# A change to a kernel

A Trainium2 kernel in raw Bass. Each change is traced through the code before it is run; then its result is given, and at the end why.

## The inputs

From the reference program:

~~~python
kernel_name = 'mk_decoder_preln_d4_seqx_r8_a0a6e4'
~~~

The reference program's inputs, by name, type and shape:

~~~text
x: float32 [16, 128, 128]
ctx_1024: float32 [16, 128, 128]
fside_SxS2_0: float32 [128, 128]
L0_attn_W_attn: float32 [128, 384]
L0_attn_W_proj: float32 [128, 128]
L0_xattn_ifgate_w: float32 [16, 384]
L0_xattn_ifgate_b: float32 [16]
L0_xattn_outnorm_w: float32 [128]
L0_ffn_w_gate: float32 [128, 8]
L0_ffn_w_noise: float32 [128, 8]
L0_ffn_Wd: float32 [8, 128, 64]
L0_ffn_bd: float32 [8, 64]
L0_ffn_Wu: float32 [8, 64, 128]
L0_ffn_bu: float32 [8, 128]
L1_attn_rotation_params: float32 [16, 8]
L1_attn_entangle_params: float32 [16, 8]
L1_xattn_ln_g: float32 [128]
L1_xattn_ln_b: float32 [128]
L1_xattn_cln_g: float32 [128]
L1_xattn_cln_b: float32 [128]
L1_xattn_Wq: float32 [128, 1024]
L1_xattn_Wkv: float32 [128, 128]
L1_xattn_Wo: float32 [1024, 128]
L1_xattn_Wff1: float32 [128, 1024]
L1_xattn_Wff2: float32 [512, 128]
L1_ffn_W1: float32 [512, 128]
L1_ffn_b1: float32 [512]
L1_ffn_W2: float32 [128, 512]
L1_ffn_b2: float32 [128]
L1_ffn_scale: float32 []
L2_attn_W_in: float32 [128, 512]
L2_attn_conv_w: float32 [256, 1, 4]
L2_attn_conv_b: float32 [256]
L2_attn_W_x: float32 [256, 96]
L2_attn_W_dt: float32 [64, 256]
L2_attn_b_dt: float32 [256]
L2_attn_A_log: float32 [256, 16]
L2_attn_D_param: float32 [256]
L2_attn_W_out: float32 [256, 128]
L2_xattn_W_q: float32 [128, 1024]
L2_xattn_W_k: float32 [128, 1024]
L2_xattn_W_v: float32 [128, 1024]
L2_xattn_W_out: float32 [1024, 128]
L2_xattn_b_out: float32 [128]
L2_ffn_w_gate: float32 [352, 128]
L2_ffn_w_up: float32 [352, 128]
L2_ffn_w_down: float32 [128, 352]
L3_attn_Wq: float32 [128, 512]
L3_attn_bq: float32 [512]
L3_attn_Wk: float32 [128, 512]
L3_attn_bk: float32 [512]
L3_attn_Wv: float32 [128, 512]
L3_attn_bv: float32 [512]
L3_attn_Wo: float32 [512, 128]
L3_attn_bo: float32 [128]
L3_attn_alpha: float32 [8, 64]
L3_attn_aug_param: float32 [1, 8, 64]
L3_attn_ln_scale: float32 [128]
L3_attn_ln_bias: float32 [128]
L3_xattn_w: float32 [1, 1, 128]
L3_xattn_u: float32 [1, 1, 128]
L3_ffn_gate_w: float32 [14, 128]
L3_ffn_w1: float32 [14, 128, 256]
L3_ffn_b1: float32 [14, 256]
L3_ffn_w2: float32 [14, 256, 128]
L3_ffn_b2: float32 [14, 128]
~~~

## The kernel

This version passes the check below. Parts that the changes do not touch are left out, as marked.

~~~python
from contextlib import ExitStack
import numpy as np
import concourse.bass as bass
from concourse import mybir
from concourse.alu_op_type import AluOpType as ALU
F32 = mybir.dt.float32
BF16 = mybir.dt.bfloat16
U32 = mybir.dt.uint32
I32 = mybir.dt.int32
ACT = mybir.ActivationFunctionType
AX = mybir.AxisListType
P = 128
NB = 16
D = 128
QUAD = 4
NQ = NB // QUAD
TOK = NB * P
QT = QUAD * P
# ... lines 19 to 50 left out
    _, lo, hi = spans(group)[0][name]
# ... lines 52 to 69 left out
class Scope:
    def __init__(self, nc, G, tag):
        self.nc, self.G, self.tag, self.stack, self.sems = nc, G, tag, ExitStack(), []
# ... lines 73 to 78 left out
    def sb(self, name, shape, dt=F32):
        return self.stack.enter_context(self.nc.sbuf_tensor(f"{self.tag}_{name}", shape, dt))
    def sem(self, name):
        handle = self.nc.alloc_semaphore(f"{self.tag}_{name}")
        self.sems.append(handle)
        return handle
# ... lines 85 to 95 left out
    def __init__(self, eng, sem, base=0):
        self.eng, self.sem, self.base, self.n = eng, sem, base, 0
# ... lines 98 to 119 left out
        link = Link(dve, own, (HALF + 6) * half)
# ... lines 121 to 143 left out
        link = Link(pool, own_pool, 5 * half)
# ... lines 145 to 151 left out
def variances(nc, dve, own, done, G, bs, eps, twice, link=None):
    st, both, apart, spread = (G.st[:, bs], *(G.spread[:, n, bs] for n in range(3)))
    link = link or Link(dve, own)
# ... lines 155 to 169 left out
    link = Link(pool, own)
# ... lines 171 to 176 left out
def normal(ops, G, b):
    return ops.tensor_scalar(G.xn[:, b, :], G.x[:, b, :], G.mean[:, b:b + 1], G.rs[:, b:b + 1], ALU.subtract, ALU.mult)
def keep_clock(nc, G, bank, n):
    for _ in range(n):
        nc.tensor.matmul(G.ps[:, bank, :], G.ident_bf[:], G.mask_kq_bf[:].unsqueeze(1).broadcast_to([P, 4, P]), start=True, stop=True)
class Ahead:
    def __init__(self, nc, G, s, first=NB - QUAD, twice=False, eps=1e-5):
        self.nc, self.G, self.first, self.twice, self.eps = nc, G, first, twice, eps
# ... lines 185 to 187 left out
        G.begun = self
# ... lines 189 to 212 left out
        self.nc, self.G, self.first, self.applied, self.twice, self.eps = nc, G, begun.first, begun.applied, begun.twice, begun.eps
# ... lines 214 to 236 left out
    def __init__(self, nc, G, s, weights, banks, gT=None, bT=None):
        self.nc, self.G, self.weights, self.banks, self.gT, self.bT = nc, G, weights, banks, gT, bT
        self.spent, G.spent = G.spent, []
        for handle in G.cleared:
            nc.release_semaphore(handle)
        G.cleared = []
        begun, G.begun = G.begun, None
# ... lines 244 to 251 left out
        nc, G = self.nc, self.G
# ... lines 253 to 259 left out
        nc, G = self.nc, self.G
# ... lines 261 to 268 left out
def layernorm(nc, G, tag, weights, src=None, outT=None, eps=1e-5, gT=None, bT=None, also=None, also_act=None,
              also_pool=None, also_pe=None, fetch=None, more=(), twice=False):
# ... lines 271 to 273 left out
        src, begun, G.begun = (lambda b: G.x[:, b, :]), G.begun, None
    first, G.started = not G.started, True
    spent, G.spent = G.spent, []
    for handle in G.cleared:
        nc.release_semaphore(handle)
    G.cleared = []
# ... lines 280 to 365 left out
def wide_attention(nc, G, cfg, gT=None, bT=None):
# ... lines 367 to 372 left out
    with Scope(nc, G, cfg.tag) as s:
# ... lines 374 to 406 left out
        for D in range(STEPS + 3):
            order += [("out", finished(D))] if finished(D) is not None else []
            order += due(D, 0) + due(D, 1)
        place = {entry: m for m, entry in enumerate(order)}
        made = {entry: n + 1 for n, entry in enumerate(e for e in order if e[0] != "out")}
        per = {kind: sum(name[0] == kind or name == "kv" and kind in "kv" for name in names) for kind in "qkv"}
        rank = {name: sum(other[0] == name[0] for other in names[:names.index(name)]) for name in names}
# ... lines 414 to 547 left out
        def _(act):
# ... lines 549 to 553 left out
            def exponentials(D, n):
                act.wait_ge(maxed, 2 * D + n + 1)
                after(act, turned, 2 * (D - 2) + n + 1)
                after(act, inverted, 2 * (D - 2) + n + 1)
                for g in range(HALF):
                    values = (biased[:, D % 2, n, :] if cfg.bias else S_of(D, n))[:, g * P:(g + 1) * P]
                    ins = nc.scalar.activation(probs[:, D % 2, n, g, :], values, ACT.Exp, bias=neg_max[:, D % 2, n, g:g + 1],
                                               accum_out=row_sum[:, D % 2, n, g:g + 1])
                ins.then_inc(exped, 1)
# ... lines 563 to 679 left out
def narrow_attention(nc, G, tag, w=None, q_scale=None, prepare=None):
# ... lines 681 to 688 left out
    first, G.started = not G.started, True
# ... lines 690 to 980 left out
        self.nc, self.G, self.w = nc, G, G.w["l3_rwkv"]
# ... lines 982 to 996 left out
        nc, G = self.nc, self.G
# ... lines 998 to 1003 left out
        quad = slice(t // 4 * QUAD, (t // 4 + 1) * QUAD)
# ... lines 1005 to 1013 left out
        link = Link(pool, self.zeroed)
# ... lines 1015 to 1020 left out
        nc, G = self.nc, self.G
# ... lines 1022 to 1065 left out
        quad = slice(q * QUAD, (q + 1) * QUAD)
# ... lines 1067 to 1069 left out
        quad = slice(q * QUAD, (q + 1) * QUAD)
# ... lines 1071 to 1091 left out
    LAST = NQ - 1
# ... lines 1093 to 1171 left out
        self.nc, self.G, self.w = nc, G, G.w["l2_mamba"]
# ... lines 1173 to 1184 left out
        nc, G = self.nc, self.G
# ... lines 1186 to 1188 left out
        nc, G, TAPS = self.nc, self.G, self.TAPS
# ... lines 1190 to 1195 left out
        nc, G = self.nc, self.G
# ... lines 1197 to 1200 left out
        nc, G, w, NS = self.nc, self.G, self.w, self.NS
# ... lines 1202 to 1210 left out
        link = Link(dve, self.own)
# ... lines 1212 to 1217 left out
        nc, G = self.nc, self.G
# ... lines 1219 to 1230 left out
def l1_ffn(nc, G, kept):
# ... lines 1232 to 1234 left out
    with Scope(nc, G, "l1_ffn") as s:
# ... lines 1236 to 1242 left out
        placed, biased, prepared, near_set, even_set, rows_made, rows_set, h_made, gelued, z_made, z_set, out_made, added = (
            s.sem(n) for n in ("placed", "biased", "prepared", "near_set", "even_set", "rows_made", "rows_set", "h_made", "gelued",
                               "z_made", "z_set", "out_made", "added"))
# ... lines 1246 to 1423 left out
def l2_xattn(nc, G):
    w = G.w["l2_xattn"]
    with Scope(nc, G, "l2_xattn_in") as s:
        bias = s.sb("bias", [P, 16, P])
        own = s.sem("own")
# ... lines 1429 to 1438 left out
def top_two(nc, dve, own, G, logits, top8, work, gates, n, nb=NB, link=None):
    link = link or Link(dve, own)
# ... lines 1441 to 1444 left out
    same, rank, more, keep = (work[:, j, :, :] for j in range(4))
# ... lines 1446 to 1460 left out
def l0_mlstm_and_moe(nc, G):
# ... lines 1462 to 1467 left out
    PAIRS = NB // 2
    with Scope(nc, G, "l0_mlstm") as s:
# ... lines 1470 to 1491 left out
        (prepared, gates_made, gates_set, logs_set, own, own_pool, rows_set, floor_set, cols_turned,
         cols_set, spread, high_set, high_taken, split_set, q_ready, e_made, s_made, exped, multiplied, summed, o_copied,
         o_turned, o_read, squared, ms_set, rrms_set, evened, added, half_set) = (s.sem(n) for n in (
# ... lines 1495 to 1512 left out
        (n_ready, n_scaled, n_normed, n_turned, n_stored, rated, less_set, less_exped, picked_set, gates_turned, gates_stored,
         m_blank, split3, made, relued, m_multiplied, out_made, m_added, c_normed, c_turned, c_stored) = (s.sem(n) for n in (
# ... lines 1515 to 1547 left out
        quad = lambda q: slice(q * QUAD, (q + 1) * QUAD)
        block = s.block()
        @block.tensor
        def _(pe):
# ... lines 1552 to 1582 left out
            for n, row in enumerate((a_row, neg_m)):
                for q in range(NQ):
                    picked = thrice[:, q, :, :].rearrange("p n k -> p (n k)")
# ... lines 1586 to 1633 left out
            def turn_tokens(q):
                pe.wait_ge(n_normed, QUAD * (q + 1))
                pe.wait_ge(gates_stored, q)
                for j in range(QUAD):
                    mm = nc.tensor.transpose(G.ps[:, N_BANK, j * P:(j + 1) * P], G.xn[:, q * QUAD + j, :], G.c["ident"])
                mm.then_inc(n_turned, 1)
            def rate(q):
                pe.wait_ge(n_stored, q + 1)
                pe.wait_ge(less_set, q)
                for j in range(QUAD):
                    mm = nc.tensor.matmul(l_at(q)[:, j * E:(j + 1) * E], G.xnT[:, q * QUAD + j, :], wm["wg"], start=True, stop=True)
                mm.then_inc(rated, 1)
            def turn_gates(q):
                pe.wait_ge(picked_set, q + 1)
                if q == 0:
                    pe.wait_ge(multiplied, NB)
                for j in range(QUAD):
                    mm = nc.tensor.matmul(G.ps[0:3 * E, N_BANK, j * P:(j + 1) * P], gates3[:, j, :, :].rearrange("p n e -> p (n e)"),
                                          G.ident_bf[:], start=True, stop=True)
                mm.then_inc(gates_turned, 1)
# ... lines 1654 to 1708 left out
        def _(act):
# ... lines 1710 to 1737 left out
            def take_tokens(q):
                act.wait_ge(n_turned, q)
                nc.scalar.copy(G.xnT[:, quad(q), :], heads4(G.ps[:, N_BANK, :])).then_inc(n_stored, 1)
# ... lines 1741 to 1749 left out
            def exponentials(q):
                act.wait_ge(less_set, q + 1)
                nc.scalar.activation(weight[:], less[:], ACT.Exp).then_inc(less_exped, 1)
            def take_gates(q):
                act.wait_ge(gates_turned, q + 1)
                act.wait_ge(m_blank, 1)
                after(act, out_made, q - 1)
                nc.scalar.copy(gatesT3[0:3 * E, q % 2, :], G.ps[0:3 * E, N_BANK, :]).then_inc(gates_stored, 1)
# ... lines 1758 to 1785 left out
        def _(dve):
# ... lines 1787 to 1829 left out
            def normals(q):
                dve.wait_ge(n_scaled, q + 1)
                for b in range(NB)[quad(q)]:
                    normal(nc.vector, G, b).then_inc(n_normed, 1)
# ... lines 1834 to 1941 left out
        def _(pool):
# ... lines 1943 to 1958 left out
            for pair in range(PAIRS):
# ... lines 1960 to 1968 left out
                nc.gpsimd.tensor_tensor(flat, flat, gain[:].unsqueeze(1).broadcast_to([P, 2, D]), ALU.mult).then_inc(evened, 1)
# ... lines 1970 to 1974 left out
def l2_mamba(nc, G, kept):
# ... lines 1976 to 1980 left out
    LAST = NQ * NS - 1
# ... lines 1982 to 1987 left out
    with Scope(nc, G, "l2_mamba") as s:
# ... lines 1989 to 2001 left out
        (zeroed, conv_made, xt_set, xc_set, z_made, zt_set, z_set,
         bc_raw, xd_made, xd_copied, high_set, high_taken, bc_set, dt_made, tanh_set, own, dtx0_set, dtx1_set,
         b_made, b_copied, c_made, c_copied, dA0_set, dA1_set, dBx0_set, dBx1_dve, dBx1_pool, h0_set, h1_set, hc0_set, hc1_set,
         sum0, sum1, skipped, y_set, out_made, added) = (s.sem(n) for n in (
# ... lines 2006 to 2385 left out
    link(v.tensor_reduce(scale, src, AX.X, ALU.max, apply_absolute_value=True))
# ... lines 2387 to 2394 left out
def l2_ffn_and_l3(nc, G):
    wf, w, we = G.w["l2_ffn"], G.w["l3_attn"], G.w["l3_moe"]
    I, IC = 352, [(0, 128), (128, 128), (256, 96)]
    H, DH, CH = 8, 64, 4
    E, EC = 14, 2
    LAST = NQ - 1
    with Scope(nc, G, "l23") as s:
# ... lines 2402 to 2417 left out
        large = s.sb("large", [P, 3 * CH * QT])
        q_sb, qk = (large[:, n * CH * QT:(n + 1) * CH * QT].rearrange("p (c t) -> p c t", c=CH) for n in range(2))
        keep = large[:, 2 * CH * QT:3 * CH * QT].rearrange("p (c b t) -> p c b t", c=CH, b=QUAD)
# ... lines 2421 to 2444 left out
        FIXED, MORE, X = 14, 7, EC * P + EC * D + EC
        TILES, GROUPS, PAIRS = FIXED + MORE, 6, 11
        rows = large[:, 0:2 * TILES * D].rearrange("p (n t d) -> p n t d", n=2, d=D)
        rowsT = s.sb("rowsT", [P, 2, QT])
# ... lines 2449 to 2454 stand in the diff
        place_of, past = s.sb("place_of", [P, QUAD, E]), s.sb("past", [P, QUAD, E])
# ... lines 2456 to 2458 left out
        weight = s.sb("weight", [P, NQ, 2, QUAD])
        places, place_f = s.sb("places", [P, NQ, 2, QUAD], I32), s.sb("place_f", [P, 2, QUAD])
        sorted_in = [nc.dram_tensor(f"sorted_in_{q}", (TILES * P, D), F32, kind="Internal").ap() for q in range(NQ)]
        sorted_out = [nc.dram_tensor(f"sorted_out_{q}", (TILES * P, D), F32, kind="Internal").ap() for q in range(NQ)]
        (empty, picked, ranked, placed, owners_set, scattered, chosen_loaded, rows_up, rows_copied, y_copied, results_stored,
         fetched_set) = (s.sem(n) for n in (
             "empty", "picked", "ranked", "placed", "owners_set", "scattered", "chosen_loaded", "rows_up", "rows_copied", "y_copied",
             "results_stored", "fetched_set"))
        rows_loaded = [s.sem(f"rows_loaded_{k}") for k in range(2)]
        (x_evened, x_rounded, x_turned, x_copied, gu_made, gated, h_made, h_evened, h_rounded, h_turned, h_copied, f_made,
         f_added, rows_turned, w_turned, w_copied) = (s.sem(n) for n in (
             "x_evened", "x_rounded", "x_turned", "x_copied", "gu_made", "gated", "h_made", "h_evened", "h_rounded",
             "h_turned", "h_copied", "f_made", "f_added", "rows_turned", "w_turned",
             "w_copied"))
        (t_ready, t_scaled, t_normed0, t_normed1, t_turned, t_copied) = (
            s.sem(n) for n in ("t_ready", "t_scaled", "t_normed0", "t_normed1", "t_turned", "t_copied"))
        (own, blank, dec_set, q_made, q_set, qk_set, s_made, s_copied, s_turned, shifted, exped, p_set, p_turned, p_copied,
         v_made, p_made, v_set, fed_set, aug_set, prod_set, o_set, out_made, out_copied, keep_set, var_ready, rstd, applied, added) = (s.sem(n) for n in (
             "own", "blank", "dec_set", "q_made", "q_set", "qk_set", "s_made", "s_copied", "s_turned", "shifted", "exped", "p_set",
             "p_turned", "p_copied", "v_made", "p_made", "v_set", "fed_set", "aug_set", "prod_set", "o_set", "out_made",
             "out_copied", "keep_set", "var_ready", "rstd", "applied", "added"))
        (pool_own, r_ready, r_scaled, shift_set, r_set, r_added, m_ready, m_scaled, m_normed) = (
            s.sem(n) for n in ("pool_own", "r_ready", "r_scaled", "shift_set", "r_set", "r_added",
                               "m_ready", "m_scaled", "m_normed"))
        (m_turned, m_copied, rated, less_max, e_exped, gates_set, gates_turned, gates_copied, h1_made, gelued, y_made, summed,
         bias_made, biased, finished, stored) = (s.sem(n) for n in (
             "m_turned", "m_copied", "rated", "less_max", "e_exped", "gates_set", "gates_turned", "gates_copied", "h1_made",
             "gelued", "y_made", "summed", "bias_made", "biased", "finished", "stored"))
        G.stored = True
# ... lines 2488 to 2490 left out
        LOADS, STORES = ((0, 4), (4, 12), (12, TILES)), ((0, 8), (8, 16), (16, TILES))
        tiles_in = lambda g: range(QUAD * g, min(QUAD * (g + 1), TILES))
        tiles_of_pair = lambda p: range(2 * p, min(2 * p + 2, TILES))
# ... lines 2494 to 2502 left out
        by_tiles = lambda a: a.rearrange("(t p) d -> p t d", p=P)
        block = s.block()
        quad = lambda q: slice(q * QUAD, (q + 1) * QUAD)
# ... lines 2506 to 2509 left out
        def _(sp):
            every = G.aps["l3_moe"][:, E:E + E * X]
            def load_rows(q):
                sp.wait_ge(scattered, 16 * 2 * QUAD * (q + 1))
                after(sp, rows_up, GROUPS * (q - 1))
# ... lines 2515 to 2517 left out
                for lo, hi in LOADS:
                    sp.dma_start(rows[:, q % 2, lo:hi, :], by_tiles(sorted_in[q])[:, lo:hi, :]).then_inc(rows_loaded[lo > 0], 16)
            def load_chosen(q):
                sp.wait_ge(owners_set, q + 1)
# ... lines 2522 to 2524 left out
                for m in range(MORE):
                    e = sp.snap(numbers[m], min_val=0, max_val=E - 1)
                    sp.dma_start(chosen[:, m, :], every[:, bass.ds(e * X, X)]).then_inc(chosen_loaded, 16)
            def store_results(q, part):
                lo, hi = STORES[part]
                sp.wait_ge(y_copied, GROUPS * q + (hi + QUAD - 1) // QUAD)
                sp.dma_start(by_tiles(sorted_out[q])[:, lo:hi, :], results[:, lo:hi, :]).then_inc(results_stored, 16)
            def store(q):
                sp.wait_ge(finished, q + 1)
                sp.dma_start(G.out[:, quad(q), :], G.x[:, quad(q), :]).then_inc(stored, 16)
# ... lines 2535 to 2541 stand in the diff
                store_results(q, 0)
# ... lines 2543 to 2553 left out
        def _(pe):
# ... lines 2555 to 2600 left out
            def project(q, j):
                pe.wait_ge(o_set, CH * (q + 1))
                if j == 0:
# ... lines 2604 to 2607 left out
                    nc.tensor.matmul(G.ps[:, O_BANK[q], :], G.c["ones_row"], w["bo"].unsqueeze(1).broadcast_to([1, QUAD, D]), start=True,
# ... lines 2609 to 2633 left out
            def attend(q):
# ... lines 2635 to 2642 left out
                for c in range(CH):
                    pe.wait_ge(qk_set, CH * q + c + 1)
                    mm = nc.tensor.matmul(G.ps[0:H, S_BANK, :], w["heads"][:, c * H:(c + 1) * H], qk[:, c, :], start=c == 0,
# ... lines 2646 to 2651 stand in the diff
                                          G.c["ident"][0:H, 0:H], start=True, stop=True)
                mm.then_inc(s_turned, 1)
# ... lines 2654 to 2662 stand in the diff
                                          G.ident_bf[:], start=True, stop=True)
                mm.then_inc(p_turned, 1)
                pe.wait_ge(p_copied, q + 1)
                for c in range(CH):
# ... lines 2667 to 2670 left out
                        v(c)
# ... lines 2672 to 2678 stand in the diff
                    gate_up(q + 2, 3)
            def turn_tokens(q):
                pe.wait_ge(m_normed, QUAD * (q + 1))
                after(pe, gates_copied, q)
                for j in range(QUAD):
                    mm = nc.tensor.transpose(G.ps[:, M_BANK, j * P:(j + 1) * P], G.xn[:, q * QUAD + j, :], G.c["ident"])
                mm.then_inc(m_turned, 1)
            def rate(q):
                pe.wait_ge(m_copied, q + 1)
                after(pe, less_max, q)
                after(pe, biased, q // 2 * 2)
                if q == 0:
                    pe.wait_ge(G.loaded["l3_moe"], 16)
                for j in range(QUAD):
                    mm = nc.tensor.matmul(G.ps[:, B_BANK, j * E:(j + 1) * E], G.xnT[:, q * QUAD + j, :], we["gate"], start=True, stop=True)
                mm.then_inc(rated, 1)
            def turn_gates(q):
                pe.wait_ge(gates_set, q + 1)
                pe.wait_ge(placed, q + 1)
                for j in range(QUAD):
                    mm = nc.tensor.transpose(G.ps[0:E, M_BANK, j * P:(j + 1) * P], gates[:, j, :], G.c["ident"])
                mm.then_inc(gates_turned, 1)
            def add_biases(q):
                pe.wait_ge(gates_copied, q + 1)
                pe.wait_ge(less_max, q // 2 * 2 + 2)
                after(pe, biased, q)
                for j in range(QUAD):
                    mm = nc.tensor.matmul(G.ps[:, B_BANK, j * P:(j + 1) * P], gates_one[:, j, :], we["b2"], start=True, stop=True)
                mm.then_inc(bias_made, 1)
            def rank(q):
                pe.wait_ge(picked, q + 1)
                pe.wait_ge(m_copied, q + 1)
                if q == 0:
                    pe.wait_ge(blank, 6)
                flat = picks[:].rearrange("p b e -> p (b e)")
                nc.tensor.matmul(G.ps[:, M_BANK, 0:QUAD * E], upto[:], flat, start=True, stop=False, skip_group_check=True)
                for j in range(QUAD - 1):
                    later = QUAD - 1 - j
                    nc.tensor.matmul(G.ps[:, M_BANK, (j + 1) * E:QUAD * E].rearrange("p (b e) -> p b e", e=E), all_ones[:],
                                     picks[:, j, :].unsqueeze(1).broadcast_to([P, later, E]),
                                     start=False, stop=j == QUAD - 2, skip_group_check=True)
                for j in range(QUAD):
                    mm = nc.tensor.matmul(G.ps[:, M_BANK, QUAD * E:QUAD * E + E], all_ones[:], picks[:, j, :], start=j == 0,
                                          stop=j == QUAD - 1, skip_group_check=True)
                mm.then_inc(ranked, 1)
            def turn_rows(gg):
                q, g = gg // GROUPS, gg % GROUPS
                pe.wait_ge(rows_loaded[g > 0], 16 * (1 if g == 0 else 2) * (q + 1))
# ... lines 2727 to 2731 left out
                mm.then_inc(rows_up, 1)
            def first(n):
                gg, p = group_of(n), n % PAIRS
                pe.wait_ge(rows_copied, gg + 1)
# ... lines 2736 to 2738 left out
                for j, t in enumerate(tiles_of_pair(p)):
                    if t >= FIXED:
                        pe.wait_ge(chosen_loaded, 16 * MORE * (n // PAIRS + 1))
# ... lines 2742 to 2745 left out
            def second(n):
                gg, p = group_of(n), n % PAIRS
                pe.wait_ge(gelued, n + 1)
                if first_pair(gg) == n:
                    after(pe, y_copied, gg - 1)
# ... lines 2751 to 2770 left out
            for q in range(NQ):
# ... lines 2772 to 2778 stand in the diff
            add_biases(0)
# ... lines 2780 to 2785 left out
            rank(1)
            turn_gates(1)
            for n in range(PAIRS * NQ):
                second(n)
                if n + 3 in begun_at:
# ... lines 2791 to 2806 stand in the diff
                act.wait_ge(x_turned, f + 1)
# ... lines 2808 to 2833 left out
            def receptance(q):
                act.wait_ge(shift_set, q + 1)
                after(act, r_added, q)
# ... lines 2837 to 2839 left out
                ins.then_inc(r_set, 1)
            def attend(q):
# ... lines 2842 to 2844 left out
                    nc.scalar.activation(aug[:, c, :], q_sb[:, c, :], ACT.Sigmoid, scale=w["aug"][:, c:c + 1]).then_inc(aug_set, 1)
# ... lines 2846 to 2859 stand in the diff
# ... lines 2860 to 2863 left out
# ... lines 2864 to 2871 stand in the diff
# ... lines 2872 to 2874 left out
            def take_tokens(q):
                act.wait_ge(m_turned, q + 1)
                nc.scalar.copy(G.xnT[:, quad(q), :], heads4(G.ps[:, M_BANK, :])).then_inc(m_copied, 1)
            def exponentials(q):
                act.wait_ge(less_max, q + 1)
                nc.scalar.activation(scores[:], logits[:], ACT.Exp).then_inc(e_exped, 1)
            def take_gates(q):
                act.wait_ge(gates_turned, q + 1)
                after(act, bias_made, q)
                nc.scalar.copy(gates_one[:].rearrange("p b t -> p (b t)"), G.ps[0:E, M_BANK, :]).then_inc(gates_copied, 1)
# ... lines 2885 to 2899 left out
            for q in range(NQ):
                act.wait_ge(rows_turned, q + 1)
                nc.scalar.copy(G.wkv_rows[:, quad(q), :], heads4(G.ps[:, q, :]))
# ... lines 2903 to 2907 left out
# ... lines 2908 to 2914 stand in the diff
# ... lines 2915 to 2917 left out
            take_gates(0)
            take_tokens(1)
            act.wait_ge(G.loaded["l3_moe"], 16)
            exponentials(1)
            for n in range(PAIRS * NQ):
                gelu(n)
                if n == 1:
                    take_out(LAST)
# ... lines 2926 to 2939 stand in the diff
            def constants():
                dve.wait_ge(dec_set, 1)
                dve.wait_ge(blank, 6)
# ... lines 2943 to 2999 left out
            def normals(q):
                dve.wait_ge(t_scaled, q + 1)
                for b in range(NB)[quad(q)][0:2]:
                    normal(nc.vector, G, b).then_inc(t_normed0, 1)
# ... lines 3004 to 3025 left out
            def attended_spreads(q):
                dve.wait_ge(added, q + 1)
                spreads(q, r_ready)
            def received_spreads(q):
                dve.wait_ge(r_added, q + 1)
                spreads(q, m_ready)
# ... lines 3032 to 3059 left out
            def below_max(q):
                dve.wait_ge(rated, q + 1)
                by_row = G.ps[:, B_BANK, 0:QUAD * E].rearrange("p (b e) -> p b e", e=E)
                link(nc.vector.tensor_reduce(total[:], by_row, AX.X, ALU.max))
                nc.vector.tensor_tensor(logits[:], by_row, along(total[:], [P, QUAD, E]), ALU.subtract).then_inc(less_max, 1)
            def best_two(q):
# ... lines 3066 to 3071 left out
                after(dve, ranked, q)
                nc.vector.tensor_copy(picks[:], gates[:]).then_inc(picked, 1)
# ... lines 3074 to 3085 left out
            def weights_of(q):
                link(nc.vector.tensor_tensor(product[:], which[:], gates[:].unsqueeze(1).broadcast_to([P, 2, QUAD, E]), ALU.mult))
                link(nc.vector.tensor_reduce(weight[:, q, :, :], product[:], AX.X, ALU.add))
            def place(q):
                dve.wait_ge(ranked, q + 1)
                upto_here = G.ps[:, M_BANK, 0:QUAD * E].rearrange("p (b e) -> p b e", e=E)
                in_all = G.ps[:, M_BANK, QUAD * E:QUAD * E + E]
                rowwise = lambda a, n: a.unsqueeze(1).broadcast_to([P, n, E])
                link(nc.vector.tensor_tensor(spill[:], along(in_all, [P, E, 3]), we["over"].unsqueeze(1).broadcast_to([P, E, 3]), ALU.is_gt))
                link(nc.vector.tensor_reduce(tiles_of[:], spill[:], AX.X, ALU.add))
                link(nc.vector.tensor_tensor_scan(ends[:], G.ones[:, 0:E], tiles_of[:], 0.0, ALU.mult, ALU.add))
                link(nc.vector.tensor_tensor(jumps[:], ends[:], tiles_of[:], ALU.subtract))
                link(nc.vector.scalar_tensor_tensor(jumps[:], jumps[:], float(P), we["jump"], ALU.mult, ALU.add))
                link.note(nc.vector.scalar_tensor_tensor(past[:], upto_here, float(P), rowwise(jumps[:], QUAD), ALU.is_gt, ALU.mult))
                link(nc.vector.tensor_tensor(place_of[:], upto_here, rowwise(we["first_row"], QUAD), ALU.add))
                link(nc.vector.tensor_tensor(place_of[:], place_of[:], past[:], ALU.add))
                link(nc.vector.tensor_tensor(product[:], which[:], place_of[:].unsqueeze(1).broadcast_to([P, 2, QUAD, E]), ALU.mult))
                link(nc.vector.tensor_reduce(place_f[:], product[:], AX.X, ALU.add))
                nc.vector.tensor_copy(places[:, q, :, :], place_f[:]).then_inc(placed, 1)
# ... lines 3105 to 3110 stand in the diff
                    normal(nc.vector, G, b).then_inc(m_normed, 1)
            def copy_rows(gg):
                dve.wait_ge(rows_up, gg + 1)
# ... lines 3114 to 3116 left out
                nc.vector.tensor_copy(rowsT[:, gg % 2, 0:n], G.ps[:, R_BANK[gg % 2], 0:n]).then_inc(rows_copied, 1)
            def copy_y(gg):
                q, tiles = gg // GROUPS, tiles_in(gg % GROUPS)
                dve.wait_ge(y_made, last_pair(gg) + 1)
                after(dve, results_stored, 16 * len(STORES) * q)
                n = len(tiles)
                nc.vector.tensor_copy(results[:, tiles[0]:tiles[0] + n, :].rearrange("p t d -> p (t d)"),
                                      G.ps[:, Y_BANK[gg % 2], 0:n * P]).then_inc(y_copied, 1)
            def take_biases(q):
                dve.wait_ge(bias_made, q + 1)
                after(dve, scattered, 16 * 2 * QUAD * (q + 1))
                nc.vector.tensor_tensor(G.xn[:, quad(q), :], G.xn[:, quad(q), :], heads4(G.ps[:, B_BANK, :]), ALU.add).then_inc(biased, 1)
            def combine(q):
                dve.wait_ge(fetched_set, 16 * 2 * QUAD * (q + 1))
                dve.wait_ge(biased, q + 1)
                for k in range(2):
                    for j in range(QUAD):
                        b = q * QUAD + j
# ... lines 3135 to 3157 left out
            for q in range(NQ):
# ... lines 3159 to 3161 left out
                multiply(q, 0)
# ... lines 3163 to 3168 stand in the diff
                if f < NQ:
# ... lines 3170 to 3172 left out
                    take_steps_off(h_scaled, h_step, h_evened)
# ... lines 3174 to 3190 stand in the diff
                if f == LAST:
# ... lines 3192 to 3201 stand in the diff
                    times_gate(f + 1, 0)
# ... lines 3203 to 3208 left out
                if f + 1 < NQ:
                    times_gate(f + 1, 2)
# ... lines 3211 to 3264 stand in the diff
                    combine(2)
# ... lines 3266 to 3271 left out
        def _(pool):
# ... lines 3273 to 3285 left out
            def attended_normals(q):
# ... lines 3287 to 3289 left out
                for b in range(NB)[quad(q)][2:4]:
                    normal(nc.gpsimd, G, b).then_inc(t_normed1, 1)
# ... lines 3292 to 3299 left out
            def add_out(q):
                mine, row = out[:, q % 2, :, :], lambda a: a.unsqueeze(1).broadcast_to([P, QUAD, D])
# ... lines 3302 to 3305 left out
            def shifts(q):
                mine = shift[:, quad(q)]
                pool.wait_ge(r_ready, q + 1)
                scales(nc, pool, None, r_scaled, G, quad(q), 1e-5, False)
                pool.wait_ge(r_scaled, q + 1)
                link(nc.gpsimd.tensor_tensor(mine, G.mean[:, quad(q)], G.rs[:, quad(q)], ALU.mult))
                nc.gpsimd.tensor_scalar(mine, mine, -1.0, None, ALU.mult).then_inc(shift_set, 1)
            def receive(q):
# ... lines 3314 to 3327 stand in the diff
                if q == 0:
                    pool.wait_ge(empty, 16 * NQ)
                for k in range(2):
                    for j in range(QUAD):
                        nc.gpsimd.indirect_dma_start(sorted_in[q], bass.IndirectOffsetOnAxis(ap=places[:, q, k, j:j + 1], axis=0),
                                                     G.xn[:, q * QUAD + j, :], None).then_inc(scattered, 16)
            def fetch(q):
                pool.wait_ge(results_stored, 16 * len(STORES) * (q + 1))
                after(pool, summed, 2 * QUAD * (q - 1))
                for k in range(2):
# ... lines 3338 to 3344 stand in the diff
            nc.gpsimd.memset(probsT[:], 0.0).then_inc(blank, 1)
            nc.gpsimd.tensor_copy(spread3[:], full(G, "const", "sel_e")).then_inc(blank, 1)
            nc.gpsimd.tensor_scalar(upto[:], G.c["mask_kq"], -1.0, None, ALU.is_ge).then_inc(blank, 1)
# ... lines 3348 to 3351 left out
            for q in range(NQ):
# ... lines 3353 to 3362 stand in the diff
                    out_scale(q - 1)
# ... lines 3364 to 3366 left out
                    attended_normals(f)
# ... lines 3368 to 3375 stand in the diff
                add_aug(q, 3)
                if f == LAST:
# ... lines 3378 to 3392 stand in the diff
            fetch(1)
            fetch(2)
            fetch(3)
def load(nc, G, aps, with_stats):
    s = Scope(nc, G, "load")
    begun = Ahead(nc, G, s, first=NB // 2) if with_stats else None
    exponent = s.sem("exponent")
# ... lines 3400 to 3437 left out
def store(nc, G, out):
    with Scope(nc, G, "store") as s:
        stored = s.sem("stored")
# ... lines 3441 to 3453 left out
        G = State()
        def sb(name, shape, dt=F32):
            return stack.enter_context(nc.sbuf_tensor(name, shape, dt))
        G.x = sb("x", [P, NB, D])
        G.xn = sb("xn", [P, NB, D])
        G.xnT = sb("xnT", [P, NB, P])
        G.ctxT = sb("ctxT", [P, NB, P])
        G.ctx1_flat = sb("ctx1", [P, NB * 8 * 17 + 16])
        G.ctx1 = G.ctx1_flat[:, 0:NB * 8 * 17].rearrange("p (b k) -> p b k", b=NB)
        G.odd_at = G.ctx1_flat[:, 0:TOK]
        G.wkv = sb("wkv", [P, NB, P])
        G.wkv_rows = G.ctxT
        G.aps, G.out = aps, out
        G.st = sb("st", [P, NB, 2, 3])
        G.spread = sb("spread", [P, 3, NB])
        G.mean, G.rs, G.rs2, G.var, G.neg_half = (sb(name, [P, NB]) for name in ("mean", "rs", "rs2", "var", "neg_half"))
        G.ones = sb("ones", [P, 512])
        G.ident_bf = sb("ident_bf", [P, P], BF16)
        G.rows3_bf = sb("rows3_bf", [P, 32], BF16)
        G.mask_qk_bf = sb("mask_qk_bf", [P, P], BF16)
        G.mask_kq_bf = sb("mask_kq_bf", [P, P], BF16)
# ... lines 3475 to 3488 left out
        G.c = G.w["const"]
        G.c["ones_row"] = G.ones[0:1, 0:P]
        G.ps = stack.enter_context(nc.psum_tensor("ps", [P, 8, 512], F32))
# ... lines 3492 to 3600 left out
~~~

## The check

Each version is built for the chip and then run in the instruction-level simulator with its race detector on. The run must end, and the outputs must be finite and agree with the reference within bounds. A version can fail by a data race, a semaphore race, a deadlock, NaN or inf, wrong values, a read of memory that it has not written, or a refusal by the build. The simulator fills memory that was never written with NaN and refuses most reads of bytes that still belong to an earlier tile.

## Change 1, to the kernel above

~~~diff
--- before.py
+++ after.py
@@ -2449,6 +2449,7 @@
         results = wide[:, 0:TILES * D].rearrange("p (t d) -> p t d", d=D)
         fetched = G.ctx1_flat[:, 0:2 * 2 * QT].rearrange("p (n k j d) -> p n k j d", n=2, k=2, d=D)
         chosen = old[:, 0:MORE * X].rearrange("p (t x) -> p t x", x=X)
+        nothing = s.sb("nothing", [P, D])
         upto, all_ones = s.sb("upto", [P, P], BF16), s.sb("all_ones", [P, P], BF16)
         picks = s.sb("picks", [P, QUAD, E], BF16)
         which, product = s.sb("which", [P, 2, QUAD, E]), s.sb("product", [P, 2, QUAD, E])
@@ -2535,7 +2536,7 @@
             lead.sync(sp)
             sp.wait_ge(blank, 1)
             for q in range(NQ):
-                sp.dma_start(sorted_in[q].rearrange("(p t) d -> p (t d)", p=P), large[:, 0:TILES * D]).then_inc(empty, 16)
+                sp.dma_start(by_tiles(sorted_in[q]), nothing[:].unsqueeze(1).broadcast_to([P, TILES, D])).then_inc(empty, 16)
             load_rows(0)
             load_chosen(0)
             for q in range(NQ):
@@ -2646,6 +2647,8 @@
                                           stop=c == CH - 1)
                 mm.then_inc(s_made, 1)
                 v(1)
+                if q == LAST:
+                    turn_tokens(0)
                 pe.wait_ge(s_copied, q + 1)
                 for j in range(QUAD):
                     mm = nc.tensor.matmul(G.ps[:, T_BANK, j * H:(j + 1) * H], s_row[:, j * P:(j + 1) * P],
@@ -2654,9 +2657,9 @@
                 if q < LAST:
                     down(q + 1)
                 else:
+                    rate(0)
                     for j in range(QUAD):
                         project(q - 1, j)
-                    turn_tokens(0)
                 pe.wait_ge(p_set, q + 1)
                 for j in range(QUAD):
                     mm = nc.tensor.matmul(G.ps[0:3 * H, T_BANK, j * P:(j + 1) * P], probs3[:, j, :, :].rearrange("p n h -> p (n h)"),
@@ -2672,7 +2675,7 @@
                     nc.tensor.matmul(G.ps[:, P_BANK[c % 2], :], spread3[:, c * P:(c + 1) * P], probsT[:],
                                      start=True, stop=True).then_inc(p_made, 1)
                     if (q, c) == (LAST, 1):
-                        rate(0)
+                        rank(0)
                     if c >= 2 and q + 2 < NQ:
                         gate_up(q + 2, c - 1)
                 if q + 2 < NQ:
@@ -2772,7 +2775,6 @@
                 turn_attended(q)
                 queries_keys(q)
                 attend(q)
-            rank(0)
             turn_gates(0)
             turn_tokens(1)
             rate(1)
@@ -2791,16 +2793,16 @@
                     turn_rows(begun_at[n + 3])
                 if n + 2 < PAIRS * NQ:
                     first(n + 2)
-                if n in (10, 20):
-                    turn_tokens(n // 10 + 1)
-                if n in (12, 22):
-                    rate(n // 10 + 1)
-                if n in (16, 25):
-                    rank(n // 10 + 1)
-                if n in (18, 27):
-                    turn_gates(n // 10 + 1)
-                if n in (8, 25, 29):
-                    add_biases({8: 1, 25: 2, 29: 3}[n])
+                if n in (8, 18):
+                    turn_tokens(2 + n // 18)
+                if n in (9, 20):
+                    rate(2 + n // 18)
+                if n in (14, 24):
+                    rank(2 + n // 18)
+                if n in (16, 27):
+                    turn_gates(2 + n // 18)
+                if n in (7, 25, 29):
+                    add_biases({7: 1, 25: 2, 29: 3}[n])
         @block.scalar
         def _(act):
             def take_x(f):
@@ -2846,14 +2848,15 @@
                 act.wait_ge(s_made, q + 1)
                 nc.scalar.copy(s_row[:], G.ps[0:H, S_BANK, :]).then_inc(s_copied, 1)
                 if q == LAST:
+                    take_tokens(0)
                     receptance(q - 2)
                 act.wait_ge(shifted, q + 1)
                 nc.scalar.activation(probs[:], probs[:], ACT.Exp, scale=DH ** -0.5).then_inc(exped, 1)
                 if q < LAST:
                     take_hidden(q + 1)
                 else:
+                    exponentials(0)
                     take_out(q - 1)
-                    take_tokens(0)
                 act.wait_ge(p_turned, q + 1)
                 nc.scalar.copy(probsT[0:3 * H, :], G.ps[0:3 * H, T_BANK, :]).then_inc(p_copied, 1)
                 for c in range(CH):
@@ -2864,8 +2867,6 @@
                     after(act, fed_set, CH * q + max(c - 1, 0))
                     nc.scalar.activation(v_sb[:, c % 2, :], G.ps[:, V_BANK[c % 2], :], ACT.Identity,
                                          bias=fresh_bv[:, c:c + 1], scale=fresh[:, c:c + 1]).then_inc(v_set, 1)
-                    if (q, c) == (LAST, 1):
-                        exponentials(0)
                     if c >= 2 and q + 2 < NQ:
                         silu(q + 2, c - 1)
                 if q + 2 < NQ:
@@ -2908,7 +2909,6 @@
             for j in range(QUAD):
                 silu(1, j)
             act.wait_ge(keep_set, 1)
-            act.wait_ge(empty, 16 * NQ)
             for q in range(NQ):
                 take_attended(q)
                 take_q(q)
@@ -2926,14 +2926,14 @@
                     take_gates(1)
                 if n == 3:
                     receptance(LAST - 1)
-                if n == 9:
+                if n == 13:
                     receptance(LAST)
+                if n in (9, 19):
+                    take_tokens(2 + n // 19)
                 if n in (12, 22):
-                    take_tokens(n // 10 + 1)
-                if n in (14, 24):
-                    exponentials(n // 10 + 1)
-                if n in (20, 28):
-                    take_gates((n + 2) // 10)
+                    exponentials(2 + n // 20)
+                if n in (18, 28):
+                    take_gates(2 + n // 20)
         @block.vector
         def _(dve):
             link = Link(dve, own)
@@ -3105,6 +3105,10 @@
                 link(nc.vector.tensor_tensor(ended[:], rowwise(ends[:], MORE), along(we["turn"], [P, MORE, E]), ALU.is_le))
                 link(nc.vector.tensor_reduce(owner[:], ended[:], AX.X, ALU.add))
                 nc.vector.tensor_scalar(owners[:, q, :], owner[:], E - 1.0, None, ALU.min).then_inc(owners_set, 1)
+            def receive(q):
+                dve.wait_ge(r_set, q + 1)
+                link(nc.vector.tensor_tensor(r[:], r[:], G.wkv_rows[:, quad(q), :], ALU.mult))
+                nc.vector.tensor_tensor(G.x[:, quad(q), :], G.x[:, quad(q), :], r[:], ALU.add).then_inc(r_added, 1)
             def received_here(q):
                 dve.wait_ge(m_scaled, q + 1)
                 for b in range(NB)[quad(q)]:
@@ -3163,6 +3167,8 @@
                 if f < NQ:
                     hidden_down()
                 multiply(q, 1)
+                if q == LAST:
+                    received_spreads(0)
                 if f < NQ:
                     find_steps(h_scaled, h_step)
                 multiply(q, 2)
@@ -3174,17 +3180,19 @@
                 if q > 1:
                     attended_spreads(q - 2)
                 if q == LAST:
-                    received_spreads(0)
+                    received_here(0)
                 subtract_top(q)
+                if q == LAST:
+                    below_max(0)
                 if 0 < q < LAST:
                     stats(q - 1)
                 shares(q)
                 if f + 1 < NQ:
                     round_x(f + 1)
                 if q == LAST:
+                    best_two(0)
                     stats(q - 1)
-                    below_max(0)
-                    received_spreads(1)
+                    place(0)
                 if f == LAST:
                     add_down(f)
                 scan(q, 0)
@@ -3192,10 +3200,7 @@
                     normals(f)
                 scan(q, 1)
                 if q == LAST:
-                    best_two(0)
-                    weights_of(0)
-                    received_here(1)
-                    place(0)
+                    received_spreads(1)
                 if f < LAST:
                     add_down(f)
                 if f + 1 < NQ:
@@ -3211,54 +3216,58 @@
                     times_gate(f + 1, 3)
                 if q > 0:
                     apply(q - 1)
+            received_here(1)
+            weights_of(0)
             below_max(1)
-            best_two(1)
-            weights_of(1)
+            attended_spreads(2)
             copy_rows(0)
             copy_rows(1)
+            best_two(1)
             place(1)
+            weights_of(1)
             take_biases(0)
             for n in range(PAIRS * NQ):
                 if n + 3 in begun_at:
                     copy_rows(begun_at[n + 3])
                 if n == 2:
-                    attended_spreads(2)
-                if n == 3:
                     stats(LAST)
                 if n == 5:
+                    receive(2)
+                    received_spreads(2)
+                if n == 6:
                     apply(LAST)
-                if n == 7:
-                    received_spreads(2)
                 if n == 8:
-                    attended_spreads(3)
-                if n == 9:
                     received_here(2)
                     take_biases(1)
+                if n == 11:
+                    below_max(2)
+                if n == 12:
+                    attended_spreads(3)
                 if n == 13:
+                    best_two(2)
+                if n == 15:
+                    place(2)
+                    weights_of(2)
+                if n == 16:
+                    receive(3)
                     received_spreads(3)
-                    below_max(2)
-                if n == 14:
+                if n == 18:
                     received_here(3)
-                if n == 15:
-                    best_two(2)
-                    weights_of(2)
-                if n == 17:
-                    place(2)
-                if n == 20:
+                if n == 21:
+                    below_max(3)
+                if n == 22:
+                    best_two(3)
+                if n == 25:
+                    place(3)
+                    weights_of(3)
+                if n == 26:
+                    take_biases(2)
+                if n == 28:
                     combine(0)
                     close(0)
-                if n == 26:
-                    take_biases(2)
-                if n == 23:
-                    below_max(3)
-                if n == 24:
-                    best_two(3)
-                    weights_of(3)
-                if n == 27:
-                    place(3)
                 if n == 33:
                     take_biases(3)
-                if n == 31:
+                if n == 36:
                     combine(1)
                     close(1)
                 if n == 42:
@@ -3314,14 +3323,9 @@
                 pool.wait_ge(r_set, q + 1)
                 link(nc.gpsimd.tensor_tensor(r[:], r[:], G.wkv_rows[:, quad(q), :], ALU.mult))
                 nc.gpsimd.tensor_tensor(G.x[:, quad(q), :], G.x[:, quad(q), :], r[:], ALU.add).then_inc(r_added, 1)
-            def received_normals(q):
+            def received_scales(q):
                 pool.wait_ge(m_ready, q + 1)
                 scales(nc, pool, None, m_scaled, G, quad(q), 1e-5, False)
-                if q > 0:
-                    return
-                pool.wait_ge(m_scaled, q + 1)
-                for b in range(NB)[quad(q)]:
-                    normal(nc.gpsimd, G, b).then_inc(m_normed, 1)
             def scatter(q):
                 pool.wait_ge(placed, q + 1)
                 pool.wait_ge(m_normed, QUAD * (q + 1))
@@ -3338,7 +3342,7 @@
                     for j in range(QUAD):
                         nc.gpsimd.indirect_dma_start(fetched[:, q % 2, k, j, :], None, sorted_out[q],
                                                      bass.IndirectOffsetOnAxis(ap=places[:, q, k, j:j + 1], axis=0)).then_inc(fetched_set, 16)
-            nc.gpsimd.memset(large[:, 0:TILES * D], 0.0).then_inc(blank, 1)
+            nc.gpsimd.memset(nothing[:], 0.0).then_inc(blank, 1)
             lead.rest.early(pool, nc.gpsimd, 1)
             nc.gpsimd.memset(all_ones[:], 1.0).then_inc(blank, 1)
             nc.gpsimd.memset(keep[:], 1.0).then_inc(blank, 1)
@@ -3353,10 +3357,10 @@
                 f = q + 1
                 if f < NQ:
                     scale_hidden_up(f)
+                if q == LAST:
+                    received_scales(0)
                 if q > 1:
                     shifts(q - 2)
-                if q == LAST:
-                    received_normals(0)
                 if q == LAST:
                     receive(q - 2)
                 if q > 0:
@@ -3368,8 +3372,8 @@
                 add_aug(q, 0)
                 add_aug(q, 1)
                 if q == LAST:
-                    received_normals(1)
                     scatter(0)
+                    received_scales(1)
                 if f < LAST:
                     attended_normals(f)
                 add_aug(q, 2)
@@ -3378,15 +3382,13 @@
                     receive(0)
                 if q > 0:
                     add_out(q - 1)
+            shifts(2)
             scatter(1)
-            shifts(LAST - 1)
             out_scale(LAST)
-            receive(LAST - 1)
+            received_scales(2)
             add_out(LAST)
-            received_normals(2)
             shifts(LAST)
-            receive(LAST)
-            received_normals(3)
+            received_scales(3)
             scatter(2)
             fetch(0)
             scatter(3)
~~~

### Trace

1. Hunks in order.
- `nothing` [P, D] F32, 512 B per partition.
- SP's `empty` DMAs read it broadcast over TILES.
- PE `attend(LAST)`: `turn_tokens(0)` goes before the `s_copied` wait (M_BANK), `rate(0)` after `s_turned` (B_BANK), `rank(0)` after the c = 1 P matmul (M_BANK).
- PE tail: new n for tokens, rate, rank, gates, biases.
- ACT: `take_tokens(0)` and `exponentials(0)` earlier, `wait_ge(empty, 16 * NQ)` gone, new tail indices.
- DVE: new `receive`, reordered q = LAST body and tail.
- Pool: `received_normals` becomes `received_scales`, the memset of `large` becomes one of `nothing`, `scatter(0)` goes before scales(1), and receives 2 and 3 leave.

2. Zero source. `memset(nothing[:], 0.0).then_inc(blank, 1)` is Pool's first blank increment, and SP waits `blank, 1`. The source is [128, 21, 128] with a middle step of 0. `by_tiles(sorted_in[q])` is (t p) d -> p t d with the same shape, contiguous in d. The Trainium skill's DMA page lets a source repeat. It names 65,535 descriptors per engine as the limit; 8 partitions times 21 runs is 168. The blank total stays the same, so the waits for 6 hold.

3. Does dropping ACT's `empty` wait expose `large`? It kept q_sb from overwriting bytes that the DMAs were reading. Those DMAs now read `nothing`. The DRAM write-after-write is still held by Pool's `wait_ge(empty, 16 * NQ)` before scatter(0). The removed memset covered columns 0:2688, used as q_sb, part of qk and rows. `keep` has its own memset. rows is filled by `load_rows` before `turn_rows`.

4. Is there a cycle at q = LAST = 3? DVE does multiply 0 and 1, then received_spreads(0), which needs r_added 1. Pool's `receive(0)` stands in its q = 2 trip, so that is met. DVE gives m_ready 1, and Pool's `received_scales(0)` opens q = 3 and gives m_scaled 1. DVE attended_spreads(1) needs added 2, from Pool's add_out(1) at q = 2. received_here(0) raises m_normed to 4. PE turn_tokens(0) passes, ACT take_tokens(0) sets m_copied 1, and PE has s_copied 4. ACT receptance(1) needs shift_set 2, from Pool shifts(1), which needs r_ready 2; both are available.

5. Continuing: PE turns s, and DVE subtract_top gives shifted. PE rate(0) has m_copied 1 and gives rated 1. DVE below_max(0) gives less_max 1, and ACT exponentials(0) comes after exped, so `shares(3)` is fed. best_two(0) gives picked 1. stats(2) needs ACT's take_out(2), fed by PE's project(2) after rate(0). place(0) needs ranked 1, which PE gives after the c = 1 P matmul.

6. Can PE reach c = 1 before DVE runs scan(3, 0)? The lines inside that loop are left out. In the passing order rate(0) stood at exactly this place and below_max(0), which waits on it, stood before scan(q, 0). PE therefore reaches it without scan(3, 0), and rank(0) needs only picked, m_copied and blank besides. No cycle.

7. place(0) now runs before the scans. Can `load_rows(0)` overwrite large[0:2688] while scans 0 and 1 still use it, or `load_chosen(0)` overwrite `old` too soon? SP's load_rows waits `scattered`. Pool's scatter(0) still follows add_aug(3, 0) and add_aug(3, 1), as before. load_chosen(0) follows load_rows(0) on SP, whose wait precedes both. The early placed and owners_set values release neither load sooner relative to those Pool steps.

8. G.xn quad 0 is now written by DVE with m_normed. Mean and rs come through m_scaled. All 16 increments of m_normed are DVE's, so the wait for `QUAD * (q + 1)` has a single source.

9. `receive` on DVE: r_added has two from Pool and two from DVE. Can a wait for 2 be met by DVE's? DVE's first waits r_set 3. ACT's receptance(2) first does `after(act, r_added, q)` with q = 2, so both Pool increments have landed. r is written by ACT before r_set, wkv_rows by ACT earlier, and G.x quad 2 by Pool before added 3, which attended_spreads(2) waited on. For q = 3, added 4 is waited at n = 12 before receive(3) at n = 16. The Trainium skill's Vector page says that DRAIN does not protect a same-engine read; `link(...)` guards r, and received_spreads waits r_added before reading x.

10. Does `place` before `weights_of` harm product, which or gates? place's reduce of product is linked before weights_of rewrites it. weights_of(0) stands before best_two(1), which rewrites which and gates. best_two(1) follows below_max(1), hence rated 2, which PE issues after turn_gates(0). The same chain holds for q = 2 (gates(1), rate at 9, below_max at 11) and q = 3 (gates(2) at 16, rate at 20, below_max at 21).

11. copy_rows(0) and (1) now precede best_two(1), while PE's rank(1) waits picked 2. If turn_rows stood after rank(1) this would hang. PE prints `rank(1)` and `turn_gates(1)` adjacent, and turn_gates(1) needs place(1), which already followed copy_rows(1) in the passing kernel. turn_rows(0) and (1) therefore precede rank(1), so there is no hang.

12. Tail for q = 2. PE n = 7 add_biases(1) needs less_max 2, gates_copied 2 and biased 1; fed. ACT n = 3 receptance(2) follows Pool shifts(2), which follows attended_spreads(2) before the loop. DVE n = 5 receive and spreads, Pool scales(2), DVE n = 8 received_here(2). PE n = 8 turn_tokens(2), ACT n = 9. PE n = 9 rate(2) needs biased 2, from DVE n = 8. DVE n = 11, ACT n = 12, DVE n = 13, PE n = 14 rank, DVE n = 15 place, PE n = 16 gates, ACT n = 18. Each producer is at the same or an earlier n, before the item that needs it.

13. Tail for q = 3. DVE n = 12 attended_spreads(3), Pool shifts(3), ACT n = 13 receptance(3), DVE n = 16 receive, Pool scales(3), DVE n = 18. PE n = 18 turn_tokens(3) needs gates_copied 3, from ACT n = 18. ACT n = 19, PE n = 20 with biased 2, DVE n = 21, ACT n = 22, DVE n = 22, PE n = 24, DVE n = 25, PE n = 27, ACT n = 28. PE add_biases(2) at n = 25 has less_max 4; take_biases(2) is at n = 26; add_biases(3) at n = 29 has gates_copied 4. Index forms: 2 + n // 18 gives 2 for 8, 9, 14, 16 and 3 for 18, 20, 24, 27. 2 + n // 19 and 2 + n // 20 give 2, then 3.

14. Rows: scatter(2) follows received_scales(3), released at DVE n = 16; PE needs group 12 at n = 19. scatter(3) needs placed 4 (n = 25) and fetch(0); group 18 is needed at n = 30. combine(0) at n = 28 and combine(1) at n = 36 only move later. fetch(2) waits `summed` 8 from combine(0), and combine(2) stays at n = 42.

15. PSUM banks. turn_tokens(0) now writes M_BANK before ACT has copied S_BANK, and rate(0) writes B_BANK while T_BANK is in use. The bank numbers are left out. M_BANK equal to S_BANK, or B_BANK equal to T_BANK, would be a race. No printed line shows either, so this stays open.

16. The printed waits close every order traced, with no missing increment. The riskiest new access is DVE's `r`/G.x update. Its order rests on `dve.wait_ge(r_set, q + 1)` with ACT's `after(act, r_added, q)`. The remaining doubt is hidden bank aliasing, a data race if present. The forecast is a pass.

Verdict before the run: it passes the check (chance of passing: 77 in 100).

### Result

The version failed with a semaphore race.

~~~text
SemaphoreRace: DVE (I-20209) waits for semaphore $175 l23_fetched_set >= 128, which can be met by Pool (I-20583) (incremented it to 16), Pool (I-20586) (incremented it to 32), Pool (I-20589) (incremented it to 48), Pool (I-20592) (incremented it to 64), Pool (I-20595) (incremented it to 80), Pool (I-20598) (incremented it to 96), Pool (I-20601) (incremented it to 112), Pool (I-20604) (incremented it to 128) and also by Pool (I-20601) (incremented it to 112), Pool (I-20604) (incremented it to 128), Pool (I-20634) (incremented it to 144), Pool (I-20637) (incremented it to 160), Pool (I-20640) (incremented it to 176), Pool (I-20643) (incremented it to 192), Pool (I-20646) (incremented it to 208), Pool (I-20649) (incremented it to 224): on hardware the wait may pass after either.
~~~

## Trying a fix

The message says that DVE's wait for `fetched_set` 128, in `combine(0)`, can also be met with later Pool increments, to 144 through 224. `fetch(0)` supplies 8 × 16 = 128; `fetch(1)` supplies the rest. `fetch(1)` waits for `results_stored` 96, hence `y_copied` 12, whose last pair is n = 21, and follows `scatter(3)`, which needs `placed` 4 from n = 25. At n = 20 `combine(0)` preceded both; the change's `if n == 28:` puts it after both. `combine(1)` at n = 36 has the same slip: `fetch(2)` needs `y_copied` 18, whose last pair is n = 32. Each wait must precede the copy that releases the next fetch. Indices 20 and 31 supply that and avoid the span from `best_two(3)` to `place(3)`, where `combine`'s left-out lines might touch shared scratch.

~~~diff
--- before.py
+++ after.py
@@ -3263,10 +3263,10 @@
                 if n == 26:
                     take_biases(2)
-                if n == 28:
+                if n == 20:
                     combine(0)
                     close(0)
                 if n == 33:
                     take_biases(3)
-                if n == 36:
+                if n == 31:
                     combine(1)
                     close(1)
~~~

Fetches 1 and 2 are now ordered after the waits of `combine(0)` and `combine(1)`; `combine(2)` at n = 42 still precedes pair 43. The wait at n = 20 needs `scatter(2)`, whose inputs come from DVE n = 15 and n = 16 at the latest, so no cycle appears. `scatter(3)` follows `copy_rows` of group 12 at n = 19, which orders its increments after the 384 counted on `scattered`. Hidden bank aliasing or left-out scratch remains the main doubt; a pass is likelier. Chance of passing: 80 in 100.

The patched version passed the check.

The run confirms that the two indices together clear the check; neither index was tested alone, and the patched version was not run on a chip. It cures the fault and gives up the later places of `combine(0)` and `combine(1)`. "Each wait must precede the copy" is too strong: for `combine(0)`, any index before `place(3)` at n = 25 would do for this race, since `scatter(3)` precedes `fetch(1)` on Pool. The shared scratch is a guess at left-out lines.

## Why change 1 failed

An increment that a wait did not count is safe when it is ordered after the wait, or after the increments that it counted. `after(pool, summed, 2 * QUAD * (q - 1))` asks for 0 at q = 1, so DVE's order alone gave the first. By the Trainium skill's DMA page, overlapping DMAs on one semaphore can fill an earlier count. A chip could therefore read stale `fetched` rows (not run).

The trace in hindsight. Step 14 went wrong. It says "combine(0) at n = 28 and combine(1) at n = 36 only move later", as though a later wait were always safe. It checked that the producers were in time, and looked at the reuse of buffers only through `summed`. It never asked what else adds to `fetched_set` before the wait.

The printed indices would have pointed to it: compare the old and the new index of each `combine` with the last pair of the next q. The calls of `copy_y` are among the left-out lines; its printed wait for `last_pair(gg) + 1` gives only the pair that it needs. `combine(2)` at n = 42 still precedes its pair.

Step 16's claim that the printed waits close every order is false for the same reason. Step 9 did put this question to `r_added`, but no step put it to `fetched_set`. The bank aliasing left open in step 15 appears in no message, and the patched version, which passed, keeps that placement.

To carry over. When a change moves a wait on a DMA semaphore later, find the earliest point at which the next batch on that semaphore can be issued; if only the old position of the wait held that batch back, keep the wait before that point, hold the next batch back until the counted increments have landed, or give each batch that can be in flight its own semaphore.
